# Reordering the forward transforms on the tensor engine, with matching moves in the scalar, vector and GpSimd programs up to the feed-forward start

A Trainium2 kernel in raw Bass, reviewed for correctness before it was run.

## The reference

~~~python
import numpy as np
import jax
import jax.numpy as jnp
def _softmax(x, axis=-1):
    return jax.nn.softmax(x, axis=axis)
def _gelu(x):
    return jax.nn.gelu(x, approximate=True)
def _silu(x):
    return jax.nn.silu(x)
def _sigmoid(x):
    return jax.nn.sigmoid(x)
def _layernorm(x, axis=-1, eps=1e-05):
    m = jnp.mean(x, axis=axis, keepdims=True)
    v = jnp.var(x, axis=axis, keepdims=True)
    return (x - m) / jnp.sqrt(v + eps)
def _scatter_add(tgt, idx, src, axis=0):
    return tgt.at[idx].add(src)
def _segment_sum(src, seg, n):
    return jax.ops.segment_sum(src, seg, n)
kernel_name = 'mk_xattn_ffn_d1_seqx_r4_c04711'
def setup_inputs(seed: int=0):
    np.random.seed(seed)
    _w = jnp.asarray
    def _rec_inputs():
        import jax
        import jax.numpy as jnp
        _rk = jax.random.key(seed)
        x = -0.0003929 + 0.9999 * jax.random.normal(jax.random.fold_in(_rk, 1), (4, 512, 256), jnp.float32)
        _lenS = 512 - jax.random.randint(jax.random.fold_in(_rk, 7), (4,), 0, max(1, 512 // 4) + 1, jnp.int32)
        _lenS2 = 512 - jax.random.randint(jax.random.fold_in(_rk, 8), (4,), 0, max(1, 512 // 4) + 1, jnp.int32)
        _ctx_1024P = jax.random.normal(jax.random.fold_in(_rk, 11), (4, 16, 256), jnp.float32)
        _ctx_1024c = jax.random.dirichlet(jax.random.fold_in(_rk, 511), 0.3 * jnp.ones((16,), jnp.float32), (4, 512))
        _ctx_1024t = jnp.einsum('bsk,bkd->bsd', _ctx_1024c, _ctx_1024P)
        _ctx_1024t = _ctx_1024t * jax.lax.rsqrt(jnp.mean(jnp.square(_ctx_1024t)) + 1e-12) * 0.953939
        ctx_1024 = 2.81802e-05 + 1.00001 * (_ctx_1024t + 0.3 * jax.random.normal(jax.random.fold_in(_rk, 611), (4, 512, 256), jnp.float32))
        return (x, ctx_1024)
    x, ctx_1024 = _rec_inputs()
    def _L0_xattn_setup():
        import math
        import jax, jax.numpy as jnp
        import numpy as np
        D_MODEL = 256
        N_HEADS = 16
        D_K = D_MODEL // N_HEADS
        def _autocorr_forward(queries, keys, values, Wq, bq, Wk, bk, Wv, bv, Wo, bo):
            B, L, D = queries.shape
            H, dk = (N_HEADS, D_K)
            q = (queries @ Wq.T + bq).reshape(B, L, H, dk)
            k = (keys @ Wk.T + bk).reshape(B, L, H, dk)
            v = (values @ Wv.T + bv).reshape(B, L, H, dk)
            qf = jnp.fft.rfft(q, axis=1)
            kf = jnp.fft.rfft(k, axis=1)
            corr = jnp.fft.irfft(qf * jnp.conj(kf), n=L, axis=1).mean(axis=-1)
            corr = corr.transpose(0, 2, 1)
            topk = min(max(1, int(math.log(L))), L)
            weights, delays = jax.lax.top_k(corr, topk)
            w = jax.nn.softmax(weights, axis=-1)
            idx = (jnp.arange(L)[None, None, None, :] - delays[..., None]) % L
            v_h = v.transpose(0, 2, 1, 3)
            gathered = jnp.take_along_axis(v_h[:, :, None], idx[..., None], axis=3)
            out = (w[..., None, None] * gathered).sum(axis=2)
            out = out.transpose(0, 2, 1, 3).reshape(B, L, D)
            return out @ Wo.T + bo
        key = jax.random.key(seed)
        ks = jax.random.split(key, 12)
        B, L, D = (8, 512, D_MODEL)
        scale = 1.0 / math.sqrt(D)
        inp = {'queries': jax.random.normal(ks[0], (B, L, D), jnp.float32), 'keys': jax.random.normal(ks[1], (B, L, D), jnp.float32), 'values': jax.random.normal(ks[2], (B, L, D), jnp.float32), 'Wq': jax.random.normal(ks[3], (D, D), jnp.float32) * scale, 'bq': jnp.zeros((D,), jnp.float32), 'Wk': jax.random.normal(ks[4], (D, D), jnp.float32) * scale, 'bk': jnp.zeros((D,), jnp.float32), 'Wv': jax.random.normal(ks[5], (D, D), jnp.float32) * scale, 'bv': jnp.zeros((D,), jnp.float32), 'Wo': jax.random.normal(ks[6], (D, D), jnp.float32) * scale, 'bo': jnp.zeros((D,), jnp.float32)}
        return inp
    _L0_xattn_all = _L0_xattn_setup()
    _L0_xattn_in = {k: v for k, v in _L0_xattn_all.items() if k in ('Wq', 'bq', 'Wk', 'bk', 'Wv', 'bv', 'Wo', 'bo')}
    del _L0_xattn_all
    def _L0_ffn_setup():
        import jax, jax.numpy as jnp
        import numpy as np
        EPS = 1e-05
        def rmsnorm(x):
            return x * jax.lax.rsqrt(jnp.mean(x * x, axis=-1, keepdims=True) + EPS)
        def act_quant(x):
            scale = 127.0 / jnp.clip(jnp.max(jnp.abs(x), axis=-1, keepdims=True), 1e-05)
            q = jnp.clip(jnp.round(x * scale), -128.0, 127.0) / scale
            return x + jax.lax.stop_gradient(q - x)
        def weight_quant(w):
            scale = 1.0 / jnp.clip(jnp.mean(jnp.abs(w)), 1e-05)
            q = jnp.clip(jnp.round(w * scale), -1.0, 1.0) / scale
            return w + jax.lax.stop_gradient(q - w)
        def bitlinear(x, w, b):
            xq = act_quant(rmsnorm(x))
            wq = weight_quant(w)
            return jnp.einsum('bsd,fd->bsf', xq, wq) + b
        key = jax.random.key(seed)
        k0, k1, k2 = jax.random.split(key, 3)
        B, S, D, F = (2, 2048, 256, 1024)
        x = jax.random.normal(k0, (B, S, D), dtype=jnp.float32)
        w1 = jax.random.normal(k1, (F, D), dtype=jnp.float32) * (1.0 / np.sqrt(D))
        b1 = jnp.zeros((F,), dtype=jnp.float32)
        w2 = jax.random.normal(k2, (D, F), dtype=jnp.float32) * (1.0 / np.sqrt(F))
        b2 = jnp.zeros((D,), dtype=jnp.float32)
        return {'x': x, 'w1': w1, 'b1': b1, 'w2': w2, 'b2': b2}
    _L0_ffn_all = _L0_ffn_setup()
    _L0_ffn_in = {k: v for k, v in _L0_ffn_all.items() if k in ('w1', 'b1', 'w2', 'b2')}
    del _L0_ffn_all
    return {'x': x, 'ctx_1024': ctx_1024, 'L0_xattn_Wq': _L0_xattn_in['Wq'], 'L0_xattn_bq': _L0_xattn_in['bq'], 'L0_xattn_Wk': _L0_xattn_in['Wk'], 'L0_xattn_bk': _L0_xattn_in['bk'], 'L0_xattn_Wv': _L0_xattn_in['Wv'], 'L0_xattn_bv': _L0_xattn_in['bv'], 'L0_xattn_Wo': _L0_xattn_in['Wo'], 'L0_xattn_bo': _L0_xattn_in['bo'], 'L0_ffn_w1': _L0_ffn_in['w1'], 'L0_ffn_b1': _L0_ffn_in['b1'], 'L0_ffn_w2': _L0_ffn_in['w2'], 'L0_ffn_b2': _L0_ffn_in['b2']}
def reference(x, ctx_1024, L0_xattn_Wq, L0_xattn_bq, L0_xattn_Wk, L0_xattn_bk, L0_xattn_Wv, L0_xattn_bv, L0_xattn_Wo, L0_xattn_bo, L0_ffn_w1, L0_ffn_b1, L0_ffn_w2, L0_ffn_b2):
    import jax
    import jax.numpy as jnp
    def _L0_xattn_ref(queries, keys, values, Wq, bq, Wk, bk, Wv, bv, Wo, bo):
        import math
        import jax, jax.numpy as jnp
        import numpy as np
        D_MODEL = 256
        N_HEADS = 16
        D_K = D_MODEL // N_HEADS
        def _autocorr_forward(queries, keys, values, Wq, bq, Wk, bk, Wv, bv, Wo, bo):
            B, L, D = queries.shape
            H, dk = (N_HEADS, D_K)
            q = (queries @ Wq.T + bq).reshape(B, L, H, dk)
            k = (keys @ Wk.T + bk).reshape(B, L, H, dk)
            v = (values @ Wv.T + bv).reshape(B, L, H, dk)
            qf = jnp.fft.rfft(q, axis=1)
            kf = jnp.fft.rfft(k, axis=1)
            corr = jnp.fft.irfft(qf * jnp.conj(kf), n=L, axis=1).mean(axis=-1)
            corr = corr.transpose(0, 2, 1)
            topk = min(max(1, int(math.log(L))), L)
            weights, delays = jax.lax.top_k(corr, topk)
            w = jax.nn.softmax(weights, axis=-1)
            idx = (jnp.arange(L)[None, None, None, :] - delays[..., None]) % L
            v_h = v.transpose(0, 2, 1, 3)
            gathered = jnp.take_along_axis(v_h[:, :, None], idx[..., None], axis=3)
            out = (w[..., None, None] * gathered).sum(axis=2)
            out = out.transpose(0, 2, 1, 3).reshape(B, L, D)
            return out @ Wo.T + bo
        return _autocorr_forward(queries, keys, values, Wq, bq, Wk, bk, Wv, bv, Wo, bo)
    def _L0_ffn_ref(x, w1, b1, w2, b2):
        import jax, jax.numpy as jnp
        import numpy as np
        EPS = 1e-05
        def rmsnorm(x):
            return x * jax.lax.rsqrt(jnp.mean(x * x, axis=-1, keepdims=True) + EPS)
        def act_quant(x):
            scale = 127.0 / jnp.clip(jnp.max(jnp.abs(x), axis=-1, keepdims=True), 1e-05)
            q = jnp.clip(jnp.round(x * scale), -128.0, 127.0) / scale
            return x + jax.lax.stop_gradient(q - x)
        def weight_quant(w):
            scale = 1.0 / jnp.clip(jnp.mean(jnp.abs(w)), 1e-05)
            q = jnp.clip(jnp.round(w * scale), -1.0, 1.0) / scale
            return w + jax.lax.stop_gradient(q - w)
        def bitlinear(x, w, b):
            xq = act_quant(rmsnorm(x))
            wq = weight_quant(w)
            return jnp.einsum('bsd,fd->bsf', xq, wq) + b
        h = bitlinear(x, w1, b1)
        h = jax.nn.gelu(h, approximate=False)
        return bitlinear(h, w2, b2)
    x = x + _L0_xattn_ref(_layernorm(x, axis=-1), ctx_1024, ctx_1024, L0_xattn_Wq, L0_xattn_bq, L0_xattn_Wk, L0_xattn_bk, L0_xattn_Wv, L0_xattn_bv, L0_xattn_Wo, L0_xattn_bo)
    x = x + _L0_ffn_ref(_layernorm(x, axis=-1), L0_ffn_w1, L0_ffn_b1, L0_ffn_w2, L0_ffn_b2)
    return x
_drawn_inputs = setup_inputs
def setup_inputs(seed=0):
    import zlib
    import numpy as np
    out = dict(_drawn_inputs(seed))
    spreads = {'L0_xattn_bq': (0.0, 0.1),
     'L0_xattn_bk': (0.0, 0.1),
     'L0_xattn_bv': (0.0, 0.1),
     'L0_xattn_bo': (0.0, 0.1),
     'L0_ffn_b1': (0.0, 0.1),
     'L0_ffn_b2': (0.0, 0.1)}
    factors = {}
    for name, (base, spread) in spreads.items():
        noise = np.random.default_rng([zlib.crc32(name.encode()), seed]).standard_normal(out[name].shape)
        drawn = base * np.exp(spread * noise) if base else spread * noise
        out[name] = jnp.asarray(drawn.astype(out[name].dtype))
    for name, factor in factors.items():
        out[name] = (out[name] * factor).astype(out[name].dtype)
    return out
~~~

## The kernel before

This version passed the check below.

Parts that the change does not touch are left out, as marked.

~~~python
from contextlib import ExitStack
import numpy as np
import concourse.bass as bass
import concourse.mybir as mybir
F32 = mybir.dt.float32
BF16 = mybir.dt.bfloat16
ALU = mybir.AluOpType
ACT = mybir.ActivationFunctionType
AX = mybir.AxisListType
P = 128
NB, L, D = 4, 512, 256
H, DK = 16, 16
FF = 1024
NA = L // P
NC = D // P
NK = FF // P
TOPK = 6
NG = 2
GR = NB // NG * H
RE_E, IM_E, RE_O, IM_O = range(4)
NPART = 6
EPS = 1e-5
ROUND = 1.5 * 2.0 ** 23
ABSENT = -3.0e38
SLOT = {0: 0, 3: 1, 2: 2, 1: 3}
# ... lines 26 to 56 left out
def build(nc, x, ctx, wq_t, wkv_t, wo_t, bq, bkv, bo, w1_t, b1, w2_t, b2, c_forward, c_corr, c_out, c_eye, c_parts, out):
    es = ExitStack()
    with es:
        def sb(name, shape, dt=F32):
            return es.enter_context(nc.sbuf_tensor(name, shape, dt))
        def sem(name):
            return es.enter_context(nc.semaphore(name))
# ... lines 64 to 70 left out
        wo = sb("wo", [P, NC, D])
        w1q = sb("w1q", [P, NC, FF], BF16)
        w2q = sb("w2q", [P, NK, D], BF16)
        w1f = sb("w1f", [P, NC * FF])
        w2f = sb("w2f", [P, NC * FF])
        bq_row = sb("bq_row", [1, D])
        bkv_row = sb("bkv_row", [1, 2 * D])
# ... lines 78 to 134 left out
        xq_t = sb("xq_t", [P, NB, NA, NC, P], BF16)
        hid = [w[:, k * FF:(k + 1) * FF] for w in (w1f, w2f) for k in range(2)]
        b1_part = sb("b1_part", [NPART, FF], BF16)
        b1_rows = sb("b1_rows", [NPART, FF], BF16)
# ... lines 139 to 168 left out
        ones = sb("ones", [P, NA, 3])
        minus_round = sb("minus_round", [P, 1])
        warm = sb("warm", [P, 1])
        psum = es.enter_context(nc.psum_tensor("psum", [P, 8, L], F32))
        def bank(i):
            return psum[:, i, :]
        K_BANKS, Q_BANKS, A_BANKS = 0, 4, 6
        I_BANKS, O_BANKS, X_BANKS = 6, 2, 4
        M_BANKS = (A_BANKS, 0)
        H_BANKS, Y_BANKS, T_BANKS = 0, 4, 6
# ... lines 179 to 187 left out
        for name in ("c_fwd_in", "wq_in", "wkv_in", "bias_in", "late_in", "b1_in", "b1_step", "b1_made", "s_full_made", "s_hi_made", "s_part_made", "s_mid_made", "aug_made", "w1_in", "w2_in", "x_in0", "x_in1", "x_in2", "x_in3", "c_in0", "c_in1", "c_in2", "c_in3",
                     "consts", "stats_made", "mv_made", "rstd_t", "rstd_made", "xn_made", "x_sum_made", "xs_made",
                     "c_sum_made", "cs_made", "spec_done", "spec_copied", "q_done", "kv_done", "kv_copied",
                     "bkv_made", "kv_biased", "q_biased", "prod_made", "prod_used", "res_made",
                     "wabs_made", "wtot_made", "wmean_made", "wdeq_made", "wscale_made", "w_step", "w_quantised",
                     "cross_a", "cross_made", "corr_done", "corr_copied", "max_made", "neg_made", "sent_made",
                     "rest_made", "exp_made", "mask_made", "gsum_made", "grec_made", "g_made", "g_t_done", "g_t_copied",
                     "g_sum_made", "gs_made", "g_f_done", "g_f_copied", "g_ready",
                     "m_ab", "out_re_made", "m_cd", "out_im_made", "at_done", "pm_copied", "at_used",
                     "stats2_made", "mv2_made", "xc_made", "xmax_made", "xv_made", "xve_made", "xr_made", "xr127_made", "xm_made", "xinv_made", "xscale_made", "xround", "xq_made", "b2_added",
# ... lines 198 to 208 left out
        def _(sp):
# ... lines 210 to 219 left out
            sp.dma_start(res[:, 2], x_v[:, 2]).then_inc(s["x_in2"], 16)
            sp.dma_start(w1f[:].rearrange("p (c n) -> p c n", c=NC), w1_t.rearrange("(c p) n -> p c n", p=P)).then_inc(s["w1_in"], 16)
            sp.dma_start(w2f[:].rearrange("p (c n) -> p c n", c=NK), w2_t.rearrange("(c p) n -> p c n", p=P)).then_inc(s["w2_in"], 16)
            sp.dma_start(res[:, 3], x_v[:, 3]).then_inc(s["x_in3"], 16)
            sp.dma_start(b1_all[:], b1.partition_broadcast(NPART)).then_inc(s["b1_in"], 16)
            sp.dma_start(parts[:], c_parts).then_inc(s["b1_in"], 16)
            sp.dma_start(to_corr[:], c_corr).then_inc(s["late_in"], 16)
            sp.dma_start(eye[:], c_eye).then_inc(s["late_in"], 16)
            sp.dma_start(to_out[:], c_out).then_inc(s["late_in"], 16)
            sp.dma_start(wo[:], wo_t.rearrange("(c p) n -> p c n", p=P)).then_inc(s["late_in"], 16)
            sp.dma_start(b2_all[:], b2.partition_broadcast(P)).then_inc(s["late_in"], 16)
            for n in (2, 3):
                sp.wait_ge(s["cs_made"], n - 1)
                sp.dma_start(ctx_in[:, n % 2], ctx_v[:, n]).then_inc(s[f"c_in{n}"], 16)
            with sp.Fori(0, NB) as m:
                for j in range(NA):
                    sp.wait_ge(s["y_made"], m * NA + (j + 1))
                    sp.dma_start(out_v[:, m, j], res[:, m, j]).then_inc(s["stored"], 16)
            sp.wait_ge(s["stored"], 16 * NA * NB)
        LATE = 5 * 16
        @block.tensor
        def _(pe):
            def spectrum(dst, even, odd, c, done):
                cols = slice(c * P, (c + 1) * P)
                parts = dst.rearrange("q (k f) -> q k f", k=4)
                pe.matmul(parts[:, 0:2, 0:64], even[:, 0, cols], forward[:, 0:128].rearrange("p (k f) -> p k f", k=2),
                          start=True, stop=False)
                pe.matmul(parts[:, 0:2, 64:128], even[:, 1, cols], forward[:, 128:256].rearrange("p (k f) -> p k f", k=2),
                          start=False, stop=False)
                pe.matmul(dst[:, 256:512], odd[:, 0, cols], forward[:, 256:512], start=False, stop=False)
                pe.matmul(dst[:, 256:512], odd[:, 1, cols], forward[:, 512:768], start=False, stop=True).then_inc(done, 1)
            pe.wait_ge(s["c_fwd_in"], 16)
            def transform(n, between=None):
                for k in range(2):
                    even, odd, made = ((c_even, c_odd, s["cs_made"]), (x_even, x_odd, s["xs_made"]))[k]
                    pe.wait_ge(made, n + 1)
                    for c in range(NC):
                        if n or k:
                            pe.wait_ge(s["spec_copied"], n * 4 + (2 * k + c - 1))
                        if (n, k, c) == (2, 1, 0):
                            pe.wait_ge(s["corr_copied"], 1)
                        if (n, k, c) == (3, 0, 1):
                            pe.wait_ge(s["g_t_copied"], 1)
                        if (n, k, c) == (3, 1, 0):
                            pe.wait_ge(s["g_f_copied"], 2)
                        spectrum(bank(A_BANKS + c), even, odd, c, s["spec_done"])
                    for fam in range(2):
                        if k == 0:
                            kv_spectra(n, fam)
                            if fam == 0 and between:
                                between()
                        else:
                            q_spectra(n, fam)
            def kv_spectra(n, fam):
                if fam == 0:
                    pe.wait_ge(s["wkv_in"], 16)
                    pe.wait_ge(s["spec_copied"], n * 4 + 2)
                for part in range(2):
                    ft = 2 * fam + part
                    if n:
                        pe.wait_ge(s["kv_copied"], n * 4 - 3 + ft)
                    for c in range(NC):
                        mm = pe.matmul(bank(K_BANKS + ft), c_f[:, c, ft * P:(ft + 1) * P], wkv[:, c, :],
                                       start=(c == 0), stop=(c == NC - 1))
                    mm.then_inc(s["kv_done"], 1)
            def q_spectra(n, fam):
                if fam == 0:
                    pe.wait_ge(s["wq_in"], 16)
                    pe.wait_ge(s["spec_copied"], n * 4 + 4)
                if n:
                    pe.wait_ge(s["prod_used"], n * 2 - 1 + fam)
                for part in range(2):
                    ft = 2 * fam + part
                    for c in range(NC):
                        mm = pe.matmul(psum[:, Q_BANKS + fam, part * D:(part + 1) * D], x_f[:, c, ft * P:(ft + 1) * P],
                                       wq[:, c, :], start=(c == 0), stop=(c == NC - 1))
                mm.then_inc(s["q_done"], 1)
            def correlate(g):
                pe.wait_ge(s["cross_made"], g * 4 + 4)
                pe.wait_ge(s["late_in"], LATE)
                if g:
                    pe.wait_ge(s["kv_copied"], 4 * NB)
                for ft in range(4):
                    mm = pe.matmul(psum[0:GR, M_BANKS[g], :], cross[:, ft, rows(g)], to_corr[:, ft, :], start=(ft == 0), stop=(ft == 3))
                mm.then_inc(s["corr_done"], 1)
            def turn_g(g):
                pe.wait_ge(s["g_made"], g + 1)
                for a in range(NA):
                    mm = pe.transpose(psum[:, M_BANKS[g] + 1, a * GR:(a + 1) * GR], chosen[:, a * P:(a + 1) * P], eye[0:GR, 0:GR])
                mm.then_inc(s["g_t_done"], 1)
            def spectrum_g(g):
                pe.wait_ge(s["gs_made"], g * 2 + 2)
                gf = psum[:, M_BANKS[g], 0:4 * GR].rearrange("p (k n) -> p k n", k=4)
                r = rows(g)
                for part in range(2):
                    pe.matmul(gf[0:64, part, :], forward[:, part * 64:(part + 1) * 64], g_even[:, 0, r], start=True, stop=True)
                    pe.matmul(gf[64:128, part, :], forward[:, 128 + part * 64:128 + (part + 1) * 64], g_even[:, 1, r], start=True, stop=True)
                for part in range(2):
                    pe.matmul(gf[:, 2 + part, :], forward[:, 256 + part * P:256 + (part + 1) * P], g_odd[:, 0, r], start=True, stop=False)
                    mm = pe.matmul(gf[:, 2 + part, :], forward[:, 512 + part * P:512 + (part + 1) * P], g_odd[:, 1, r], start=False, stop=True)
                mm.then_inc(s["g_f_done"], 1)
            transform(0)
            transform(1)
            transform(2, between=lambda: correlate(0))
            turn_g(0)
            transform(3, between=lambda: spectrum_g(0))
            def inverse(n, c):
                if c == 0:
                    pe.wait_ge(s["out_re_made"], n + 1)
                    pe.wait_ge(s["out_im_made"], n + 1)
                if n:
                    pe.wait_ge(s["at_used"], n * 4 + (c - 3))
                else:
                    pe.wait_ge(s["spec_copied"], 4 * NB)
                for ft in range(4):
                    fam, part = divmod(ft, 2)
                    mm = pe.matmul(psum[:, I_BANKS + c, fam * D:(fam + 1) * D], out_f[:, fam, part, c * P:(c + 1) * P],
                                   to_out[:, ft, :], start=(ft == 0), stop=(ft == 3))
                mm.then_inc(s["at_done"], 1)
            def project(n, half):
                if half == 0:
                    pe.wait_ge(s["at_used"], n * 4 + 2)
                for k in range(2):
                    a = 2 * half + k
                    for c in range(NC):
                        mm = pe.matmul(psum[:, O_BANKS + half, k * D:(k + 1) * D], out_t[:, c, SLOT[a], :], wo[:, c, :],
                                       start=(c == 0), stop=(c == NC - 1))
                mm.then_inc(s["at_done"], 1)
            def turn_x(n):
                pe.wait_ge(s["aug_made"], n + 1)
                pe.wait_ge(s["xq_made"], n + 1)
                t = x_bank(0).rearrange("p (a c r) -> p a c r", a=NA, c=NC)
                for a in range(NA):
                    for c in range(NC):
                        pe.transpose(t[:, a, c, :], xq[:, a, c * P:(c + 1) * P], eye16[:])
                for a in range(NA):
                    mm = pe.transpose(x_bank(1)[0:NPART, a * P:(a + 1) * P], aug[:, a, :], eye16[:])
                mm.then_inc(s["xt_done"], 1)
            inverse(0, 0)
            inverse(0, 1)
            correlate(1)
            project(0, 0)
            project(0, 1)
            inverse(1, 0)
            inverse(1, 1)
            turn_g(1)
            spectrum_g(1)
            project(1, 0)
# ... lines 368 to 375 left out
            def up(m, j, first=False):
# ... lines 377 to 381 left out
                for half in range(2):
                    cols = slice(half * L, (half + 1) * L)
                    dst = bank(H_BANKS + 2 * (j % 2) + half)
                    for c in range(NC):
                        pe.matmul(dst, xq_t[:, m, j, c, :], w1q[:, c, cols], start=(c == 0), stop=False)
                    mm = pe.matmul(dst, aug_t[:, m, j, :], b1_rows[:, cols], start=False, stop=True)
                mm.then_inc(s["h_done"], 1)
            def turn_h(m, j, first=False):
# ... lines 390 to 396 left out
            def down(m, j):
                m, j, t = tile(m, j, 3)
                pe.wait_ge(s["ht_copied"], t + 1)
                for k in range(NK):
                    mm = pe.matmul(psum[:, Y_BANKS + j % 2, 0:D], hq_t[:, j % 2, k, :], w2q[:, k, :],
                                   start=(k == 0), stop=(k == NK - 1))
                mm.then_inc(s["y_done"], 1)
            pe.wait_ge(s["w_quantised"], 2)
            pe.wait_ge(s["b1_made"], 1)
            pe.wait_ge(s["at_used"], 4 * NB)
            up(0, 0, True)
            up(0, 1, True)
            turn_x(2)
            up(0, 2, True)
            turn_h(0, 2, True)
            pe.wait_ge(s["xt_copied"], 2 * NB - 2)
            turn_x(3)
            up(0, 3, True)
            pe.wait_ge(s["xt_copied"], 2 * NB)
            down(0, 3)
            turn_h(0, 3, True)
            with pe.Fori(1, NB) as m:
                for j in range(NA):
                    up(m, j)
                    down(m, j)
                    turn_h(m, j)
            down(NB, 0)
            turn_h(NB, 0)
            down(NB, 1)
            turn_h(NB, 1)
            down(NB, 2)
        @block.scalar
        def _(act):
            def copy_spectra(n, k):
                for c in range(NC):
                    act.wait_ge(s["spec_done"], n * 4 + (2 * k + c + 1))
                    act.copy((c_f, x_f)[k][:, c, :], bank(A_BANKS + c)).then_inc(s["spec_copied"], 1)
            def copy_kv(n, ft):
                act.wait_ge(s["kv_done"], n * 4 + (ft + 1))
                act.copy(kv_f[:, n, ft, :], bank(K_BANKS + ft)).then_inc(s["kv_copied"], 1)
            def exponents(g):
                act.wait_ge(s["neg_made"], g + 1)
                act.wait_ge(s["corr_copied"], g + 1)
                act.activation(expd[:], corr[:, 0:L], ACT.Exp, bias=neg_top[:, 0:1]).then_inc(s["exp_made"], 1)
            def copy_g(g):
                act.wait_ge(s["g_t_done"], g + 1)
                act.copy(g_t[:, :, rows(g)], psum[:, M_BANKS[g] + 1, 0:NA * GR].rearrange("p (a n) -> p a n", a=NA)).then_inc(s["g_t_copied"], 1)
            def last_weight_step():
                for k, (w, wq_) in enumerate(((w1f, w1q), (w2f, w2q))):
                    act.wait_ge(s["w_step"], 3 + k)
                    act.activation(wq_[:].rearrange("p c n -> p (c n)"), w[:], ACT.Identity,
                                   bias=minus_round[:, 0:1]).then_inc(s["w_quantised"], 1)
            act.wait_ge(s["consts"], 1)
            act.activation(warm[:], half_neg[:, 0:1], ACT.Exp)
            for n in range(NB):
                copy_spectra(n, 0)
                copy_kv(n, 0)
                copy_kv(n, 1)
                copy_kv(n, 2)
                copy_kv(n, 3)
                copy_spectra(n, 1)
                if n == 2:
                    exponents(0)
                    copy_g(0)
                if n == 1:
                    last_weight_step()
            def inverse_copy(n, c):
                act.wait_ge(s["at_done"], n * 4 + (c + 1))
                act.copy(pm[:, c], psum[:, I_BANKS + c, 0:2 * P]).then_inc(s["pm_copied"], 1)
            def centre(n):
                act.wait_ge(s["mv2_made"], n + 1)
                if n:
                    act.wait_ge(s["xround"], n)
                for a in range(NA):
                    ins = act.activation(xc[:, a, :], res[:, n, a, :], ACT.Identity, bias=mv[:, a, 0:1], scale=-1.0)
                ins.then_inc(s["xc_made"], 1)
            def round_x(n):
                act.wait_ge(s["xround"], n + 1)
                act.activation(xq[:].rearrange("p a d -> p (a d)"), xround[:].rearrange("p a d -> p (a d)"), ACT.Identity,
                               bias=minus_round[:, 0:1]).then_inc(s["xq_made"], 1)
            def copy_x(n):
                act.wait_ge(s["xt_done"], n + 1)
                act.copy(aug_t[:, n].rearrange("k a r -> k (a r)"), x_bank(1)[0:NPART, 0:NA * P]).then_inc(s["xt_copied"], 1)
                act.copy(xq_t[:, n].rearrange("p a c r -> p (a c r)"), x_bank(0)).then_inc(s["xt_copied"], 1)
            inverse_copy(0, 0)
            inverse_copy(0, 1)
            exponents(1)
            act.activation(warm[:], half_neg[:, 0:1], ACT.Gelu)
            inverse_copy(1, 0)
            inverse_copy(1, 1)
            copy_g(1)
            centre(0)
            for n in (2, 3):
                inverse_copy(n, 0)
                round_x(n - 2)
                inverse_copy(n, 1)
                centre(n - 1)
                copy_x(n - 2)
            def gelu(m, j, first=False):
                _, _, t = tile(m, j, 0)
# ... lines 497 to 503 left out
            def copy_h(m, j, first=False):
# ... lines 505 to 508 left out
                act.copy(hq_t[:, j % 2].rearrange("p k r -> p (k r)"), t_bank(j % 2)).then_inc(s["ht_copied"], 1)
            gelu(0, 0, True)
            round_x(2)
            gelu(0, 1, True)
            copy_x(2)
            gelu(0, 2, True)
            copy_h(0, 2, True)
            copy_x(3)
            gelu(0, 3, True)
            copy_h(0, 3, True)
            with act.Fori(1, NB) as m:
                for j in range(NA):
# ... lines 521 to 525 left out
        def _(dve):
# ... lines 527 to 547 left out
            def multiply(n):
                for fam in range(2):
                    q = psum[:, Q_BANKS + fam, :].rearrange("p (k d) -> p k d", k=2)
                    k_re, k_im = kv_f[:, n, 2 * fam, 0:D], kv_f[:, n, 2 * fam + 1, 0:D]
                    dve.wait_ge(s["q_done"], n * 2 + (fam + 1))
                    if fam == 0:
                        dve.scalar_tensor_tensor(q[0:1, 0, :], bq_row[:], float(L), q[0:1, 0, :], ALU.mult, ALU.add).then_inc(s["q_biased"], 1)
                        dve.wait_ge(s["kv_biased"], n + 1)
                        dve.wait_ge(s["q_biased"], n + 1)
                    dve.wait_ge(s["kv_copied"], n * 4 + (2 * fam + 2))
                    dve.tensor_tensor(prod[:, 0:2, :], q, kv_f[:, n, 2 * fam:2 * fam + 2, 0:D], ALU.mult)
                    dve.tensor_tensor(prod[:, 2, :], q[:, 1, :], k_re, ALU.mult)
                    dve.tensor_tensor(prod[:, 3, :], q[:, 0, :], k_im, ALU.mult).then_inc(s["prod_made"], 1)
                    dve.wait_ge(s["prod_made"], n * 2 + (fam + 1))
                    dve.tensor_reduce(prod_sum[:, fam, :, bass.ds(n * H, H)], prod[:].rearrange("p k (h d) -> p k h d", d=DK),
                                      AX.X, ALU.add).then_inc(s["prod_used"], 1)
                    dve.wait_ge(s["prod_used"], n * 2 + (fam + 1))
            dve.memset(half_neg[:], -0.5)
            dve.memset(eps[:], EPS)
# ... lines 567 to 569 left out
            dve.memset(minus127[:], -127.0)
            dve.memset(minus_round[:], -ROUND)
            dve.memset(ones[:], 1.0)
            dve.memset(one_neg[:], -1.0).then_inc(s["consts"], 1)
            dve.memset(corr[:, L:L + 2], ABSENT).then_inc(s["consts"], 1)
            def sum_weights():
                for k, (w, arrived) in enumerate(((w1f, s["w1_in"]), (w2f, s["w2_in"]))):
                    dve.wait_ge(arrived, 16)
                    dve.tensor_reduce(wsum[:, k:k + 1], w[:], AX.X, ALU.add, apply_absolute_value=True).then_inc(s["wabs_made"], 1)
            def quantise_weights():
                dve.wait_ge(s["wtot_made"], 1)
# ... lines 581 to 586 left out
                dve.wait_ge(s["wscale_made"], 1)
                for k, w in enumerate((w1f, w2f)):
                    dve.tensor_scalar(w[:], w[:], wscale[:, k:k + 1], 1.0, ALU.mult, ALU.min).then_inc(s["w_step"], 1)
                for k, w in enumerate((w1f, w2f)):
                    dve.wait_ge(s["w_step"], 1 + k)
                    dve.tensor_scalar(w[:], w[:], -1.0, ROUND, ALU.max, ALU.add).then_inc(s["w_step"], 1)
            def part_b1():
                dve.wait_ge(s["b1_in"], 32)
# ... lines 595 to 609 left out
            def choose(g):
                dve.wait_ge(s["corr_done"], g + 1)
                dve.tensor_copy(corr[:, 0:L], psum[0:GR, M_BANKS[g], :]).then_inc(s["corr_copied"], 1)
                dve.wait_ge(s["corr_copied"], g + 1)
                dve.max(top[:], corr[:, 0:L]).then_inc(s["max_made"], 1)
                dve.wait_ge(s["max_made"], g + 1)
# ... lines 616 to 630 left out
            def combine_g(g):
                r = rows(g)
                dve.wait_ge(s["g_t_copied"], g + 1)
                dve.tensor_tensor(g_sum[:, :, r], g_t[:, 0:2, r], g_t[:, 2:4, r], ALU.add).then_inc(s["g_sum_made"], 1)
                dve.tensor_tensor(g_odd[:, :, r], g_t[:, 0:2, r], g_t[:, 2:4, r], ALU.subtract).then_inc(s["gs_made"], 1)
# ... lines 636 to 638 left out
            def copy_g_spectrum(g):
                r = rows(g)
                dve.wait_ge(s["g_f_done"], g + 1)
                gf = psum[:, M_BANKS[g], 0:4 * GR].rearrange("p (f k n) -> p f k n", f=2, k=2)
                dve.tensor_copy(g_re[:, :, r], gf[:, :, 0, :]).then_inc(s["g_f_copied"], 1)
                dve.tensor_copy(g_im[:, :, r], gf[:, :, 1, :]).then_inc(s["g_f_copied"], 1)
                dve.wait_ge(s["g_f_copied"], g * 2 + 2)
                dve.tensor_copy(g_rx[:, :, r], g_re[:, :, r]).then_inc(s["g_ready"], 1)
                dve.wait_ge(s["g_ready"], g * 3 + 1)
# ... lines 648 to 689 left out
            def row_max(n):
                dve.wait_ge(s["xc_made"], n + 1)
                dve.tensor_reduce(xmax[:], xc[:], AX.X, ALU.max, apply_absolute_value=True).then_inc(s["xmax_made"], 1)
            def quantise_x(n):
                dve.wait_ge(s["xscale_made"], n + 1)
# ... lines 695 to 752 left out
            row_max(0)
            residual(1)
            quantise_x(0)
            mean_var2(1)
            for n in (2, 3):
                inverse_out(n, 0)
                inverse_out(n, 1)
                if n + 1 < NB:
                    out_re_products(n + 1)
                row_max(n - 1)
                if n + 1 < NB:
                    out_re(n + 1)
                residual(n)
                quantise_x(n - 1)
                mean_var2(n)
            def hidden_max(m, j):
                _, _, t = tile(m, j, 0)
                dve.wait_ge(s["hid_made"], t + 1)
                dve.tensor_reduce(hmax[:, j:j + 1], hid[j], AX.X, ALU.max, apply_absolute_value=True).then_inc(s["hmax_made"], 1)
            def quantise_h(m, j, first=False):
                m, j, t = tile(m, j, 1)
                dve.wait_ge(s["hscale_made"], t + 1)
                dve.tensor_scalar(hid[j], hid[j], hscale[:, j:j + 1], ROUND, ALU.mult, ALU.add).then_inc(s["hround"], 1)
                dve.wait_ge(s["hround"], t + 1)
                if not first or j >= 2:
                    dve.wait_ge(s["ht_done"], t - 1)
                dve.tensor_scalar(hq[:, j % 2, :], hid[j], ROUND, None, ALU.subtract).then_inc(s["hq_made"], 1)
            def finish(m, j):
                m, j, t = tile(m, j, 3)
                dve.wait_ge(s["y_done"], t + 1)
                dve.wait_ge(s["hdeq_made"], t + 1)
                dve.wait_ge(s["b2_added"], t + 1)
                dve.scalar_tensor_tensor(res[:, m, j, :], psum[:, Y_BANKS + j % 2, 0:D], hdeq[:, j:j + 1],
                                         res[:, m, j, :], ALU.mult, ALU.add).then_inc(s["y_made"], 1)
            dve.wait_ge(s["mv2_made"], NB)
            for a in range(NA):
                ins = dve.tensor_scalar(xc[:, a, :], res[:, NB - 1, a, :], mv[:, a, 0:1], -1.0, ALU.subtract, ALU.mult)
            ins.then_inc(s["xc_made"], 1)
            row_max(NB - 1)
            hidden_max(0, 0)
            dve.wait_ge(s["xq_made"], NB - 1)
            quantise_x(NB - 1)
            dve.wait_ge(s["xround"], NB)
            dve.wait_ge(s["xt_done"], NB - 1)
            dve.tensor_scalar(xq[:].rearrange("p a d -> p (a d)"), xround[:].rearrange("p a d -> p (a d)"), ROUND, None,
                              ALU.subtract).then_inc(s["xq_made"], 1)
            hidden_max(0, 1)
            quantise_h(0, 1, True)
            hidden_max(0, 2)
            quantise_h(0, 2, True)
            finish(0, 3)
            hidden_max(0, 3)
            quantise_h(0, 3, True)
            with dve.Fori(1, NB) as m:
                for j in range(NA):
                    finish(m, j)
                    hidden_max(m, j)
                    quantise_h(m, j)
            finish(NB, 0)
            quantise_h(NB, 0)
            finish(NB, 1)
            finish(NB, 2)
        @block.gpsimd
        def _(pool):
            def layer_rstd(n):
                pool.wait_ge(s["mv_made"], n + 1)
                pool.tensor_scalar(var_all[:], mv[:, :, 1], 1.0, EPS, ALU.mult, ALU.add).then_inc(s["rstd_t"], 1)
                pool.wait_ge(s["rstd_t"], n + 1)
                pool.tensor_tensor(rstd[:], var_all[:], half_neg[:], ALU.pow).then_inc(s["rstd_made"], 1)
            def combine(n, p):
                pool.tensor_tensor(c_sum[:], ctx_in[:, p, 0:2, :], ctx_in[:, p, 2:4, :], ALU.add).then_inc(s["c_sum_made"], 1)
                if n:
                    pool.wait_ge(s["spec_done"], n * 4 - 2)
                pool.tensor_tensor(c_odd[:], ctx_in[:, p, 0:2, :], ctx_in[:, p, 2:4, :], ALU.subtract)
                pool.wait_ge(s["c_sum_made"], n + 1)
                pool.tensor_tensor(c_even[:, 0, :], c_sum[:, 0, :], c_sum[:, 1, :], ALU.add)
                pool.tensor_tensor(c_even[:, 1, :], c_sum[:, 0, :], c_sum[:, 1, :], ALU.subtract).then_inc(s["cs_made"], 1)
            def bias_kv(n):
                pool.wait_ge(s["kv_copied"], n * 4 + 1)
                row = kv_f[0:1, n, RE_E, :]
                pool.tensor_tensor(row, row, bkv_dc[:], ALU.add).then_inc(s["kv_biased"], 1)
            def bias_res(n):
# ... lines 835 to 862 left out
            def out_im(n):
# ... lines 864 to 866 left out
                pool.tensor_tensor(out_f[:, :, 1, :], m_c[:], m_d[:], ALU.add).then_inc(s["out_im_made"], 1)
            def h_math(m, j, first=False):
                p = slice(j, j + 1)
                _, _, t = tile(m, j, 0)
# ... lines 871 to 885 left out
                pool.tensor_tensor(hdeq[:, p], hm[:, p], wdeq[:, 1:2], ALU.mult).then_inc(s["hdeq_made"], 1)
            def x_rms(n):
                pool.wait_ge(s["mv2_made"], n + 1)
                pool.tensor_tensor(xv[:], mv[:, :, 1], eps1[:], ALU.mult).then_inc(s["xv_made"], 1)
# ... lines 890 to 892 left out
                pool.tensor_tensor(xr[:], xve[:], half_neg[:], ALU.pow).then_inc(s["xr_made"], 1)
            def x_scale(n):
                pool.wait_ge(s["xmax_made"], n + 1)
                pool.wait_ge(s["xr_made"], n + 1)
                pool.tensor_tensor(xr127[:], xr[:], minus127[:], ALU.mult).then_inc(s["xr127_made"], 1)
                for a in range(NA):
                    ins = pool.tensor_scalar(xm[:, a:a + 1], xmax[:, a:a + 1], xr[:, a:a + 1], 1e-5, ALU.mult, ALU.max)
                ins.then_inc(s["xm_made"], 1)
                pool.wait_ge(s["xm_made"], n + 1)
                pool.tensor_tensor(xinv[:], xm[:], one_neg[:], ALU.pow).then_inc(s["xinv_made"], 1)
                pool.wait_ge(s["xinv_made"], n + 1)
                pool.tensor_tensor(xdeq[:, n], xm[:], wdeq[:, 0:1].broadcast_to([P, NA]), ALU.mult)
                pool.wait_ge(s["xr127_made"], n + 1)
                pool.tensor_tensor(xscale[:], xinv[:], xr127[:], ALU.mult).then_inc(s["xscale_made"], 1)
                pool.tensor_tensor(s_full[:], xinv[:], winv[:].broadcast_to([P, NA]), ALU.mult).then_inc(s["s_full_made"], 1)
                if n:
                    pool.wait_ge(s["xt_done"], n)
                pool.wait_ge(s["s_full_made"], n + 1)
                pool.tensor_tensor(aug[:, :, 0:3], s_full[:].unsqueeze(2).broadcast_to([P, NA, 3]), ones[:], ALU.mult).then_inc(s["s_hi_made"], 1)
                pool.wait_ge(s["s_hi_made"], n + 1)
                pool.tensor_tensor(s_part[:], s_full[:], aug[:, :, 0], ALU.subtract).then_inc(s["s_part_made"], 1)
                pool.wait_ge(s["s_part_made"], n + 1)
                pool.tensor_tensor(aug[:, :, 3:5], s_part[:].unsqueeze(2).broadcast_to([P, NA, 2]), ones[:, :, 0:2], ALU.mult).then_inc(s["s_mid_made"], 1)
                pool.wait_ge(s["s_mid_made"], n + 1)
                pool.tensor_tensor(aug[:, :, 5], s_part[:], aug[:, :, 3], ALU.subtract).then_inc(s["aug_made"], 1)
            def add_b2(m, j):
                if j == 0:
                    pool.wait_ge(s["xc_made"], m + 1)
                pool.tensor_tensor(res[:, m, j, :], res[:, m, j, :], b2_all[:], ALU.add).then_inc(s["b2_added"], 1)
            pool.wait_ge(s["late_in"], LATE)
            pool.wait_ge(s["w_quantised"], 2)
            for n in (0, 1):
                out_im_products(n)
                out_im(n)
            x_rms(0)
            x_scale(0)
            out_im_products(2)
            out_im(2)
            out_im_products(3)
            x_rms(1)
            out_im(3)
            x_scale(1)
            for n in (2, 3):
                x_rms(n)
                x_scale(n)
            for j in range(NA):
                add_b2(0, j)
                h_math(0, j, True)
            with pool.Fori(1, NB) as m:
                for j in range(NA):
                    add_b2(m, j)
                    h_math(m, j)
def kernel(**inputs):
    import concourse.bacc as bacc
    from concourse.bass_utils import run_bass_kernel_spmd
    def given(name):
        return np.ascontiguousarray(inputs[name])
    def turned(name):
        return np.ascontiguousarray(np.asarray(inputs[name]).T)
    forward, to_corr, to_out, eye, parts = dft_constants()
    arrays = {
        "x": given("x"),
        "ctx": given("ctx_1024"),
        "wq_t": turned("L0_xattn_Wq"),
        "wkv_t": np.concatenate([turned("L0_xattn_Wk"), turned("L0_xattn_Wv")], axis=1),
        "wo_t": turned("L0_xattn_Wo"),
        "bq": given("L0_xattn_bq"),
        "bkv": np.concatenate([given("L0_xattn_bk"), given("L0_xattn_bv")]),
        "bo": given("L0_xattn_bo"),
        "w1_t": turned("L0_ffn_w1"),
        "b1": given("L0_ffn_b1"),
        "w2_t": turned("L0_ffn_w2"),
        "b2": given("L0_ffn_b2"),
        "c_forward": forward,
        "c_corr": to_corr,
        "c_out": to_out,
        "c_eye": eye,
        "c_parts": parts,
    }
    nc = bacc.Bacc("TRN2", target_bir_lowering=False, num_devices=1)
    args = [nc.dram_tensor(f"in_{k}", a.shape, mybir.dt.from_np(a.dtype), kind="ExternalInput").ap() for k, a in arrays.items()]
    out = nc.dram_tensor("out", (NB, L, D), F32, kind="ExternalOutput").ap()
    build(nc, *args, out)
    r = run_bass_kernel_spmd(nc, [{f"in_{k}": a for k, a in arrays.items()}], core_ids=[0])
    return r.results[0]["out"]
~~~

## The change

For batches 1 to 3 the context and input spectra are now computed back to back, before the key/value and query projections. The tensor engine then has dense work while the scalar engine drains the two spectrum banks. The scalar engine's copies follow the new order, and the last weight-quantising step moves into gaps of batch 2. The first hidden-layer maxima and scales move ahead of the last batch's quantisation, so that the feed-forward pipeline fills sooner. Waits that guarded the old order on banks 6 and 7 are placed anew.

~~~diff
--- before.py
+++ after.py
@@ -255,22 +255,21 @@
                     pe.wait_ge(made, n + 1)
                     for c in range(NC):
                         if n or k:
                             pe.wait_ge(s["spec_copied"], n * 4 + (2 * k + c - 1))
-                        if (n, k, c) == (2, 1, 0):
-                            pe.wait_ge(s["corr_copied"], 1)
-                        if (n, k, c) == (3, 0, 1):
-                            pe.wait_ge(s["g_t_copied"], 1)
-                        if (n, k, c) == (3, 1, 0):
-                            pe.wait_ge(s["g_f_copied"], 2)
+                        if (n, k) == (3, 0):
+                            pe.wait_ge(s["g_t_copied" if c else "corr_copied"], 1)
                         spectrum(bank(A_BANKS + c), even, odd, c, s["spec_done"])
-                    for fam in range(2):
-                        if k == 0:
-                            kv_spectra(n, fam)
-                            if fam == 0 and between:
-                                between()
-                        else:
-                            q_spectra(n, fam)
+                    if k == n == 0:
+                        kv_spectra(0, 0)
+                        kv_spectra(0, 1)
+                if n:
+                    kv_spectra(n, 0)
+                    if between:
+                        between()
+                    kv_spectra(n, 1)
+                q_spectra(n, 0)
+                q_spectra(n, 1)
             def kv_spectra(n, fam):
                 if fam == 0:
                     pe.wait_ge(s["wkv_in"], 16)
                     pe.wait_ge(s["spec_copied"], n * 4 + 2)
@@ -329,9 +328,9 @@
                     pe.wait_ge(s["out_im_made"], n + 1)
                 if n:
                     pe.wait_ge(s["at_used"], n * 4 + (c - 3))
                 else:
-                    pe.wait_ge(s["spec_copied"], 4 * NB)
+                    pe.wait_ge(s["g_f_copied"], 2)
                 for ft in range(4):
                     fam, part = divmod(ft, 2)
                     mm = pe.matmul(psum[:, I_BANKS + c, fam * D:(fam + 1) * D], out_f[:, fam, part, c * P:(c + 1) * P],
                                    to_out[:, ft, :], start=(ft == 0), stop=(ft == 3))
@@ -440,27 +439,27 @@
                 act.activation(expd[:], corr[:, 0:L], ACT.Exp, bias=neg_top[:, 0:1]).then_inc(s["exp_made"], 1)
             def copy_g(g):
                 act.wait_ge(s["g_t_done"], g + 1)
                 act.copy(g_t[:, :, rows(g)], psum[:, M_BANKS[g] + 1, 0:NA * GR].rearrange("p (a n) -> p a n", a=NA)).then_inc(s["g_t_copied"], 1)
-            def last_weight_step():
-                for k, (w, wq_) in enumerate(((w1f, w1q), (w2f, w2q))):
-                    act.wait_ge(s["w_step"], 3 + k)
-                    act.activation(wq_[:].rearrange("p c n -> p (c n)"), w[:], ACT.Identity,
-                                   bias=minus_round[:, 0:1]).then_inc(s["w_quantised"], 1)
+            def last_weight_step(k):
+                act.wait_ge(s["w_step"], 3 + k)
+                act.activation((w1q, w2q)[k][:].rearrange("p c n -> p (c n)"), (w1f, w2f)[k][:], ACT.Identity,
+                               bias=minus_round[:, 0:1]).then_inc(s["w_quantised"], 1)
             act.wait_ge(s["consts"], 1)
             act.activation(warm[:], half_neg[:, 0:1], ACT.Exp)
             for n in range(NB):
                 copy_spectra(n, 0)
-                copy_kv(n, 0)
-                copy_kv(n, 1)
-                copy_kv(n, 2)
-                copy_kv(n, 3)
-                copy_spectra(n, 1)
+                if n:
+                    copy_spectra(n, 1)
+                for ft in range(4):
+                    copy_kv(n, ft)
+                    if n == 2 and ft % 2 == 0:
+                        last_weight_step(ft // 2)
+                if n == 0:
+                    copy_spectra(n, 1)
                 if n == 2:
                     exponents(0)
                     copy_g(0)
-                if n == 1:
-                    last_weight_step()
             def inverse_copy(n, c):
                 act.wait_ge(s["at_done"], n * 4 + (c + 1))
                 act.copy(pm[:, c], psum[:, I_BANKS + c, 0:2 * P]).then_inc(s["pm_copied"], 1)
             def centre(n):
@@ -783,22 +782,22 @@
                 dve.wait_ge(s["hdeq_made"], t + 1)
                 dve.wait_ge(s["b2_added"], t + 1)
                 dve.scalar_tensor_tensor(res[:, m, j, :], psum[:, Y_BANKS + j % 2, 0:D], hdeq[:, j:j + 1],
                                          res[:, m, j, :], ALU.mult, ALU.add).then_inc(s["y_made"], 1)
+            hidden_max(0, 0)
             dve.wait_ge(s["mv2_made"], NB)
             for a in range(NA):
                 ins = dve.tensor_scalar(xc[:, a, :], res[:, NB - 1, a, :], mv[:, a, 0:1], -1.0, ALU.subtract, ALU.mult)
             ins.then_inc(s["xc_made"], 1)
             row_max(NB - 1)
-            hidden_max(0, 0)
+            hidden_max(0, 1)
+            quantise_h(0, 1, True)
             dve.wait_ge(s["xq_made"], NB - 1)
             quantise_x(NB - 1)
             dve.wait_ge(s["xround"], NB)
             dve.wait_ge(s["xt_done"], NB - 1)
             dve.tensor_scalar(xq[:].rearrange("p a d -> p (a d)"), xround[:].rearrange("p a d -> p (a d)"), ROUND, None,
                               ALU.subtract).then_inc(s["xq_made"], 1)
-            hidden_max(0, 1)
-            quantise_h(0, 1, True)
             hidden_max(0, 2)
             quantise_h(0, 2, True)
             finish(0, 3)
             hidden_max(0, 3)
@@ -924,25 +923,28 @@
             for n in (0, 1):
                 out_im_products(n)
                 out_im(n)
             x_rms(0)
-            x_scale(0)
             out_im_products(2)
             out_im(2)
+            x_scale(0)
             out_im_products(3)
             x_rms(1)
             out_im(3)
             x_scale(1)
-            for n in (2, 3):
-                x_rms(n)
-                x_scale(n)
-            for j in range(NA):
+            x_rms(2)
+            x_scale(2)
+            x_rms(3)
+            h_math(0, 0, True)
+            x_scale(3)
+            add_b2(0, 0)
+            for j in range(1, NA):
+                h_math(0, j, True)
                 add_b2(0, j)
-                h_math(0, j, True)
             with pool.Fori(1, NB) as m:
                 for j in range(NA):
+                    h_math(m, j)
                     add_b2(m, j)
-                    h_math(m, j)
 def kernel(**inputs):
     import concourse.bacc as bacc
     from concourse.bass_utils import run_bass_kernel_spmd
     def given(name):
~~~

## The check

The check is the build for the chip, then a run in the instruction-level simulator with its race detector on. The run must end, and the outputs must be finite and agree with the reference within bounds. The ways it can end:

A. it passes
B. a data race: two accesses to the same memory (SBUF, PSUM or DRAM) that nothing orders, a PSUM bank conflict among them
C. a semaphore race: a wait that different increments can meet, or an increment or clear that is not ordered with a wait and can change what the wait sees
D. deadlock or hang: instructions wait on each other for ever, whether the build finds the cycle, the simulator stops, or the run times out
E. NaN or inf turns up in an output or on the way
F. wrong values: finite, but they differ from the reference by more than the check allows
G. a read of memory that was never written or still holds another tile's data, or an access out of bounds
H. the build refuses the kernel: no space, an operand or instruction that the hardware rules do not allow, or a check of the builder such as low-precision accumulation
I. the chip stops the program with an error

## The review, before the run

**PSUM banks 6 and 7, the riskiest area.** Four users share them: `spectrum(bank(A_BANKS + c), ...)`, `correlate(0)` and `spectrum_g(0)` in `M_BANKS[0]` = 6, and `turn_g(0)` in 7. `inverse` takes both later.

In the old order, `correlate(0)` ran after the context spectra of n=2 and before the input spectra. The bank's last reader was then the copy that raises `spec_copied` to 9. `kv_spectra(2, 0)` waits for 10, which covered it.

In the new order, the tensor engine runs the spectra k=0 c=0,1, then k=1 c=0,1, then `kv_spectra(2, 0)`, then `between()`, which is `correlate(0)`. Bank 6 now holds the input spectrum k=1, c=0. Its reader is `act.copy((c_f, x_f)[k][:, c, :], bank(A_BANKS + c))`, whose increment takes `spec_copied` to 11.

The tensor engine has waited for the following before the correlation matmul:
- Loop wait `n * 4 + (2 * k + c - 1)`: at most 8+2+1-1 = 10.
- `kv_spectra(2, 0)`: `spec_copied` 10, and `kv_copied` 5 and 6. The latter are batch 1 copies, which the scalar engine issues before `copy_spectra(2, 1)`.
- `correlate(0)`: `cross_made` 4 and `late_in`. The `kv_copied` wait there applies only `if g`.

`cross_made` cannot supply the edge indirectly. In the passing version, `correlate(0)` had to complete before the n=2 input spectra were issued, and the producer of `cross` is not among the changed lines. It therefore cannot depend on copy 11.

So the write to `psum[0:GR, 6, :]` and the scalar read of `psum[:, 6, :]` have no order. Four fp32 matmuls of `kv_spectra` between them probably let the copy finish in time, but that is timing and not an edge. The Trainium skill's PSUM page requires accesses by two engines to the same bank and quadrant to be kept apart.

**The same pattern at n=3.** `spectrum_g(0)` writes bank 6 after the n=3 input spectrum, whose copy is `spec_copied` 15. The tensor engine has seen 14, `kv_copied` 9 and 10, and `gs_made` 2, which comes from group 0 work. The wait for 16 is in `q_spectra(3, 0)`, after `between()`.

**Other bank uses.**
- `turn_g(0)` on bank 7 follows `q_spectra(2, 0)`, which waits for 12. Safe.
- n=3, k=0 waits for `corr_copied` (c=0) and `g_t_copied` (c=1). Safe.
- `inverse(0, c)` waits for `g_f_copied` 2 for bank 6. Bank 7 is covered by the wait for 16 in `q_spectra(3, 0)`. Safe.
- `correlate(1)` on bank 0 still waits for `kv_copied` 16. Safe.

**Semaphore order.** `spec_done` and `spec_copied` still advance as n, k, c on both engines, and `kv_copied` as n, ft. The counts match. For n=0 the scalar order keeps the old sequence, as the tensor engine does.

**SBUF reuse.** `c_f` and `x_f` are overwritten only after `spec_done` 4n+1 and 4n+3. Both come after the previous batch's projections in tensor order. `c_odd` is guarded by `spec_done` 4n-2. Safe.

**Weights.** `last_weight_step(k)` waits for `w_step` 3 and 4, which were already reached earlier in the old schedule. GpSimd still waits for `w_quantised` 2.

**Feed-forward start.**
- `hidden_max(0, 0)` needs `hid_made` 1, which depends on batch 0, the weights and, through the tensor engine's wait for `at_used` `4 * NB`, the residuals of all four batches, which the vector engine issues earlier.
- `gelu(0, 1)` follows `round_x(2)`, satisfied by `quantise_x(2)` before the tail.
- GpSimd `h_math(0, 0)` needs that first maximum. `x_scale(3)` then needs `xmax_made` 4, which the vector engine issues without waiting for `x_scale(3)`.
- `quantise_h(0, 1, True)` needs `hscale_made` 1, available before `x_scale(3)`. No cycle found.
- `finish` lags three tiles, so swapping `add_b2` and `h_math` still satisfies `b2_added` and `hdeq_made`.

**Not visible.** The vector engine's order of input preparation against `choose(0)` and `copy_g_spectrum(0)` is left out. `xs_made` 3 and 4 are now needed before the correlation and before `spectrum_g(0)`, so a hang is possible there. Arithmetic, shapes and dtypes are unchanged.

Least trust: `correlate(0)` inside `transform(2)`, with `spectrum_g(0)` next.

A 0.08, B 0.77, C 0.02, D 0.08, E 0.01, F 0.02, G 0.01, H 0.005, I 0.005.

Forecast: B.

## The result

The version failed with a data race.

~~~text
PsumBankConflict: PSUM bank conflict (core 0): PE WRITE(psum) and the earlier Activation READ(psum) both use PSUM bank 6, partitions 0-31, and nothing orders them: the earlier instruction is Activation instruction #20 and engine PE is only synchronized with Activation instructions through #19. Two engines may not access one 2048-byte PSUM bank within the same 32-partition quadrant at the same time, reads included and whether or not their bytes overlap (here partitions 0-127 on Activation and 0-31 on PE): the bank is one single-ported RAM per partition and the hardware does not arbitrate. On trn2 the NEFF runs to completion and NRT reports TRAINIUM_NC_ERROR_TYPE_PSUM_COLLISION (NRT_EXEC_COMPLETED_WITH_ERR, code 1004), a colliding read can return corrupted data and a colliding Activation or DVE write is mostly dropped; measured for every pairing of a PE write, an Activation read or write and a DVE read or write in one block, clean across quadrants and across banks. Order the two with a semaphore wait, or put them on different banks. (neuron-cc's scheduler fences such pairs, in a pass concourse does not run; Tile serializes the accesses to each PSUM bank.)
Prior Instruction I-861 : ACT TensorCopy wait:S[spec_done]>=11 out=[dt.float32@x_f_set:[[1024, 128], [1, 512]]] in=[dt.float32@psum_set+3072:[[4096, 128], [1, 512]]]  update:S[spec_copied]++1
Current Instruction I-266 :  PE Matmult wait:S[late_in]>=80 out=[dt.float32@psum_set+3072:[[4096, 32], [1, 512]]] in=[dt.float32@to_corr_set:[[2048, 128], [1, 512]], dt.float32@cross_set:[[256, 128], [1, 32]]] start_tensor_calc=True stop_tensor_calc=False tile_size=(128, 32) tile_position=(0, 0) 
~~~

## The repair

A later version passed the same check. Against the failing version:

~~~diff
--- before.py
+++ after.py
@@ -259,18 +259,19 @@
                         if (n, k) == (3, 0):
                             pe.wait_ge(s["g_t_copied" if c else "corr_copied"], 1)
                         spectrum(bank(A_BANKS + c), even, odd, c, s["spec_done"])
                     if k == n == 0:
                         kv_spectra(0, 0)
                         kv_spectra(0, 1)
                 if n:
                     kv_spectra(n, 0)
                     if between:
+                        pe.wait_ge(s["spec_copied"], n * 4 + 4)
                         between()
                     kv_spectra(n, 1)
                 q_spectra(n, 0)
                 q_spectra(n, 1)
             def kv_spectra(n, fam):
                 if fam == 0:
                     pe.wait_ge(s["wkv_in"], 16)
                     pe.wait_ge(s["spec_copied"], n * 4 + 2)
                 for part in range(2):
~~~

## Why

**The fault.** The change moves the input spectra of a batch ahead of its key/value projections, so `between()` now runs after all four spectra of the batch. For n=2 `between` is `correlate(0)`. It writes `psum[0:GR, M_BANKS[g], :]`, and `M_BANKS[0]` is 6. Bank 6 is also `bank(A_BANKS + c)` for c=0, the spectrum bank that the scalar engine drains.

**The arithmetic.** Each batch raises `spec_copied` four times, in the order k=0 c=0, k=0 c=1, k=1 c=0, k=1 c=1. For n=2 the values are 9, 10, 11 and 12. Bank 6 is read by the copies that raise it to 9 and 11.

Before the correlation the tensor engine has waited for at most 10. One source is the loop wait `n * 4 + (2 * k + c - 1)` at k=1, c=1. The other is `pe.wait_ge(s["spec_copied"], n * 4 + 2)` in `kv_spectra(2, 0)`. Its `kv_copied` waits there are for 5 and 6, which are batch 1 copies. `cross_made` carries no such order either. In the version before, the n=2 input spectra waited for `corr_copied`, and that comes after the correlation. So `cross_made` could not depend on copy 11, and the visible change to the vector program comes much later.

The message agrees by count. The warm-up `Exp` is Activation instruction 1, and batches 0 and 1 have eight copies each, 2 to 17. `copy_spectra(2, 0)` is 18 and 19, and `copy_spectra(2, 1)` begins at 20. The tool names #20 as the unordered read, waiting `spec_done` >= 11 and writing `x_f`, with the tensor engine synchronised through #19. Instruction 19 is the copy that raises `spec_copied` to 10. The PSUM offset of 3072 elements is 6 x 512, bank 6.

**Why the old order was safe.** `correlate(0)` then ran between the context and input spectra. The last reader of bank 6 was copy 9, and `kv_spectra(2, 0)` already waited for 10. The change removed that cover without any edit to the correlation itself.

**The repair.** It adds one line before `between()`: `pe.wait_ge(s["spec_copied"], n * 4 + 4)`. For n=2 it waits for 12, which includes copy 11. It gives a real order between the scalar read and the tensor write, so it cures the fault. It cannot lock up, because the scalar engine issues `copy_spectra(n, 1)` before that batch's `copy_kv` calls. Those spectrum copies wait only for spectra that the tensor engine has already issued. By the code `n * 4 + 3` would be enough for bank 6. That value is not run.

The same line serves n=3. There `between` is `spectrum_g(0)`, which also writes bank 6, and the last reader is copy 15 while the tensor engine had waited for 14. The printed message names the n=2 conflict and not this second one. It follows from the code.

**Unrelated lines.** The repair touches nothing else and the later version passed. So the moved `corr_copied`, `g_t_copied` and `g_f_copied` waits, the scalar reorder, the split `last_weight_step`, and the vector and GpSimd moves did not cause a failure in this check.

## On a chip

It can do harm if the two accesses overlap: the Trainium skill's PSUM page says that hardware does not arbitrate two engines in one bank and quadrant, that the run ends with status 1004, and that a colliding read mostly returns wrong data, here in `x_f`. Whether they would overlap in time is not shown. After the wait for 10 the tensor engine still has the four matmuls of the k=1, c=1 spectrum and four of `kv_spectra(2, 0)` to run, which may let the copy finish first.

## The review in hindsight

The review was right, in the letter and in the place. The deciding step was setting the highest `spec_copied` value the tensor engine had waited for, 10, against the value raised by the last reader of bank 6, 11. It then closed the indirect path through `cross_made` by the dependency in the passing version. It also named `spectrum_g(0)` as the same pattern, and the repair's single wait covers both.

One small flaw is the count of what lies between the copy and the write. The review names "Four fp32 matmuls of `kv_spectra`". The four matmuls of the k=1, c=1 spectrum come there as well, so the slack in time is larger than stated. This does not alter the missing order.

The hang it left open over `xs_made` is closed by the later pass, since the repair leaves that order untouched.

## What to carry to other kernels

When work on one engine is reordered, list for each shared PSUM bank the last reader on each other engine before every write in the new order, and compare that reader's semaphore value with the highest value the writer has waited for. A wait that covered a hook by accident in the old order may no longer cover it in the new one, even where it still stands in front of the hook, as the wait in `kv_spectra(2, 0)` does here. Apply the same count to every call that the hook can carry, because a report may name one conflict and not the next, as here. Matmuls in between are time and not an order.
